# A change to a kernel

A Trainium2 kernel in raw Bass. Each change is traced through the code before it is run; then its result is given, and at the end why.

## The inputs

From the reference program:

~~~python
kernel_name = 'mk_conv_seq_d1_conv_nchw512_e7a863'
_drawn_inputs = setup_inputs
def setup_inputs(seed: int = 0):
    np.random.seed(seed)
    _w = jnp.asarray
    def _rec_inputs():
        import jax
        import jax.numpy as jnp
        _gk = jax.random.key(seed)
        x = -0.0001732 + 1 * jax.random.normal(jax.random.fold_in(_gk, 1), (4, 512, 48, 48), jnp.float32)
        return x
    x = _rec_inputs()
    def _L0_conv_setup():
        import jax, jax.numpy as jnp
        import numpy as np
        import math
        C = 512
        N_HEADS = 8
        N_GROUPS = 32
        EPS = 1e-05
        key = jax.random.key(seed)
        k1, k2, k3 = jax.random.split(key, 3)
        B, H, W = (4, 48, 48)
        x = jax.random.normal(k1, (B, C, H, W), dtype=jnp.float32)
        gn_w = jnp.ones((C,), jnp.float32)
        gn_b = jnp.zeros((C,), jnp.float32)
        qkv_w = jax.random.normal(k2, (3 * C, C), jnp.float32) * (1.0 / math.sqrt(C))
        qkv_b = jnp.zeros((3 * C,), jnp.float32)
        proj_w = jax.random.normal(k3, (C, C), jnp.float32) * (1.0 / math.sqrt(C))
        proj_b = jnp.zeros((C,), jnp.float32)
        return {'x': x, 'gn_w': gn_w, 'gn_b': gn_b, 'qkv_w': qkv_w, 'qkv_b': qkv_b, 'proj_w': proj_w, 'proj_b': proj_b}
    _L0_conv_all = _L0_conv_setup()
    _L0_conv_in = {k: v for k, v in _L0_conv_all.items() if k in ('gn_w', 'gn_b', 'qkv_w', 'qkv_b', 'proj_w', 'proj_b', )}
    del _L0_conv_all
    return {
        "x": x,
        "L0_conv_gn_w": _L0_conv_in["gn_w"],
        "L0_conv_gn_b": _L0_conv_in["gn_b"],
        "L0_conv_qkv_w": _L0_conv_in["qkv_w"],
        "L0_conv_qkv_b": _L0_conv_in["qkv_b"],
        "L0_conv_proj_w": _L0_conv_in["proj_w"],
        "L0_conv_proj_b": _L0_conv_in["proj_b"],
    }
def setup_inputs(seed=0):
    import zlib
    import numpy as np
    out = dict(_drawn_inputs(seed))
    spreads = {'L0_conv_gn_w': (1.0, 0.2),
     'L0_conv_gn_b': (0.0, 0.1),
     'L0_conv_qkv_b': (0.0, 0.1),
     'L0_conv_proj_b': (0.0, 0.1)}
    factors = {}
    for name, (base, spread) in spreads.items():
        noise = np.random.default_rng([zlib.crc32(name.encode()), seed]).standard_normal(out[name].shape)
        drawn = base * np.exp(spread * noise) if base else spread * noise
        out[name] = jnp.asarray(drawn.astype(out[name].dtype))
    for name, factor in factors.items():
        out[name] = (out[name] * factor).astype(out[name].dtype)
    return out
~~~

## The kernel

This version passes the check below. Parts that the changes do not touch are left out, as marked.

~~~python
import concourse.bass as bass
from concourse import mybir
from contextlib import ExitStack
def attention_block_program(nc, x, gn_w, gn_b, wqkv_t, bqk, bv, wproj_t, bproj, att, out):
    fp32 = mybir.dt.float32
    fp32r = mybir.dt.float32r
    ALU = mybir.AluOpType
    ACT = mybir.ActivationFunctionType
    AX = mybir.AxisListType
    B, C, T = x.shape
    H = 8
    D = C // H
    CT = C // 128
    GROUP = C // 32
    EPS = 1e-5
    QK_SCALE = float(D) ** -0.25
    PAIRS = H // 2
    N = 384
    QB = 2 * N
    BLOCKS = T // QB
    KT = T // 128
    CH = T // N
    STEPS = BLOCKS * KT
    PSTEPS = 2 * STEPS
    UNITS = KT * CH
    AUX_FIRST, AUX_LAST = 8, 47
    STATS_AT = 1
    NORM_AT, NORM_STEPS = 18, 7
    PIECES = 4
    VG = KT // 3
    RING = 6
    BATCH = 3
    BY_VECTOR = ((0, 1, 3, 5, 7, 12, 17), (0, 1, 9, 17), (0, 1, 9, 13, 15, 17))
    ADDED = tuple((tiles, tuple(kt for kt in range(KT) if kt not in tiles)) for tiles in BY_VECTOR)
    ADDS = tuple(tuple(len(tiles[e]) - 1 for tiles in ADDED) for e in range(2))
    FINS = 2 * BLOCKS
    PRIMED = 1
    PJ = CH * CT
    INNER, LAST, END = range(3)
    def plan(kind_of_pair):
        within, before, after = ([[] for _ in range(PSTEPS)] for _ in range(3))
        for par in range(2):
            t0 = par * STEPS
            more = not (kind_of_pair == END and par == 1)
            for c in range(CH if more else 0):
                before[t0 + 1 + c].append(("prep", c))
            for j in range(BLOCKS):
                t = t0 + (j + 1) * KT + (2 if j == BLOCKS - 1 else 3)
                if t < PSTEPS:
                    before[t].append(("finish", par * BLOCKS + j))
                    if j < BLOCKS - 1:
                        for i in range(PIECES):
                            before[t + 1 + i].append(("recip", (par * BLOCKS + j, i)))
            room = [(s, slot) for s in range(AUX_FIRST, AUX_LAST + 1) for slot in (within, before, after)
                    if slot is not after or not any(k == "recip" for k, _ in before[t0 + s])]
            for u in range(UNITS if more else 0):
                s, slot = room[u * len(room) // UNITS]
                slot[t0 + s].append(("aux", u))
            if more:
                before[t0 + AUX_LAST + 2].append(("maxrow", 0))
        if kind_of_pair != END:
            for g, t in enumerate((49, 50, 51, 52, 53, 53)):
                before[STEPS + t].append(("v", g))
        if kind_of_pair == LAST:
            for i in range(CT):
                for part in range(BLOCKS):
                    before[STATS_AT + (BLOCKS * i + part) // 2].append(("stats", (i, part)))
                    before[NORM_AT + NORM_STEPS * i + part].append(("normalize", (i, part)))
            before[10].append(("groupmean", 0))
            before[12].append(("groupvar", 0))
            before[13].append(("sqrt", 0))
            before[14].append(("coefs", 0))
        return within, before, after
    PLANS = [plan(kind) for kind in (INNER, LAST, END)]
    BANKS = 3
    FIRST_VG = UNITS // (VG - 2)
    POOLED = ("prep", "v", "aux", "maxrow", "finish", "groupmean", "groupvar")
    TAIL = ("finish", FINS - 1)
    def use_key(par, kind, i):
        return (par, kind, i) if kind in ("prep", "aux", "maxrow") else (kind, i)
    def deal(keys):
        return {k: (n % BANKS, n // BANKS) for n, k in enumerate(keys)}
    def pair_uses(kind_of_pair):
        within, before, after = PLANS[kind_of_pair]
        keys = [use_key(t // STEPS, kind, i) for t in range(PSTEPS)
                for kind, i in within[t] + before[t] + after[t] if kind in POOLED]
        return deal(keys + [TAIL])
    def first_units(c):
        return [u for u in range(UNITS) if max(u // CH * 128 // N, u % CH) == c]
    def first_uses():
        keys = [("groupmean", 0), ("groupvar", 0), ("bias", 0), ("prep", 0)]
        units = 0
        for c in range(CH):
            if c + 1 < CH:
                keys.append(("prep", c + 1))
            for u in first_units(c):
                keys.append(("aux", u))
                units += 1
                if units % FIRST_VG == FIRST_VG // 2 and units // FIRST_VG < VG - 2:
                    keys.append(("v", units // FIRST_VG))
        return deal(keys + [("v", VG - 2), ("maxrow", 0), ("v", VG - 1)])
    USES = [pair_uses(kind) for kind in (INNER, LAST, END)]
    FIRST_USES = first_uses()
    def uses_in(table, bank):
        return sum(1 for k, _ in table.values() if k == bank)
    def uses_before(bank, b, p):
        pair, last = uses_in(USES[INNER], bank), uses_in(USES[LAST], bank)
        return uses_in(FIRST_USES, bank) + b * ((PAIRS - 1) * pair + last) + p * pair
    def use(kp, b, p, key):
        bank, n = USES[kp][key]
        return bank, uses_before(bank, b, p) + n
    with ExitStack() as ctx:
        def sb(name, shape, dt=fp32):
            return ctx.enter_context(nc.sbuf_tensor(name, shape, dt))
        def sem(name):
            return ctx.enter_context(nc.semaphore(name))
        q_hi_hi = [sb(f"q_hi_hi{i}", [128, T], fp32r) for i in range(2)]
        q_lo_max = [sb(f"q_lo_max{i}", [D + 1, T], fp32r) for i in range(2)]
        k_hi_lo = [sb(f"k_hi_lo{i}", [128, T], fp32r) for i in range(2)]
        k_hi_one = [sb(f"k_hi_one{i}", [D + 1, T], fp32r) for i in range(2)]
        xn = sb("xn", [128, CT, T])
        xtile = sb("xtile", [128, T])
        v_even = sb("v_even", [128, KT, D])
        v_odd = sb("v_odd", [128, KT, D])
        v_odd_next = sb("v_odd_next", [128, KT, D])
        probs = sb("probs", [128, RING * QB])
        denom = sb("denom", [128, 2, 2, QB])
        qk_full = sb("qk_full", [D, 2, N])
        o_raw = sb("o_raw", [128, N])
        sums = sb("sums", [128, N])
        recip = sb("recip", [128, N])
        o_norm = sb("o_norm", [128, N])
        wqk = [sb(f"wqk{i}", [128, CT, 128]) for i in range(2)]
# ... lines 134 to 139 left out
        ones = sb("ones", [128, D])
        maxima = sb("maxima", [128, UNITS])
        neg_max = sb("neg_max", [128, KT])
        max_rows = sb("max_rows", [KT, 128], fp32r)
# ... lines 144 to 148 left out
        def cols(n):
            return small[:, CT * n:CT * (n + 1)]
# ... lines 151 to 154 left out
        def xres(i):
            return probs[:, 2 * QB * i:2 * QB * (i + 1)].rearrange("p (o n) -> p o n", n=N)
        proj_sb = denom[:, :, :, :].rearrange("p a e (h n) -> p (a e h) n", n=N)
        def chunk_of(buf):
            return buf[:, 0:CT * N].rearrange("p (k n) -> p k n", n=N)
        att_hi = [chunk_of(q_hi_hi[1]), chunk_of(k_hi_lo[1])]
        wproj_full = xtile[:, 0:CT * C].rearrange("p (k n) -> p k n", n=C)
        scores = ctx.enter_context(nc.psum_tensor("scores", [128, 2, 2, 512], fp32))
        oacc = ctx.enter_context(nc.psum_tensor("oacc", [128, 512], fp32))
        pool_banks = ctx.enter_context(nc.psum_tensor("pool_banks", [128, BANKS, 512], fp32))
# ... lines 165 to 172 left out
        consts_made = sem("consts_made")
# ... lines 174 to 185 left out
        hi_ready = sem("hi_ready")
        lo_ready = sem("lo_ready")
        q_copied = [sem(f"q_copied{i}") for i in range(CH)]
        k_copied = sem("k_copied")
# ... lines 190 to 194 left out
        probs_ready = sem("probs_ready")
# ... lines 196 to 211 left out
        def first_batch(k):
            return isinstance(k, int)
        def adder(t):
            return 0 if t % KT in ADDED[t // KT % BLOCKS][0] else 1
        def adds_before(e, j):
            return sum(ADDS[e]) * (j // BLOCKS) + sum(ADDS[e][:j % BLOCKS])
        def adds_in_pairs(e, g):
            return 2 * sum(ADDS[e]) * g
        def adds_by(t):
            e, j = adder(t), t // KT
            return adds_before(e, j) + max(1, ADDED[j % BLOCKS][e].index(t % KT))
        def wait_full(engine, u):
            engine.wait_ge(bank_full[u[0]], u[1] + 1)
        def wait_free(engine, u):
            engine.wait_ge(bank_free[u[0]], u[1] + 1)
        def pair_no(b, p):
            return b * PAIRS + p
        @block.sync
        def _(sp):
            def load_wqk(h, buf):
                src = wqkv_t.rearrange("(k c) h n -> c k h n", c=128)[:, :, bass.ds(h, 1), 0:2 * D]
                sp.dma_start(wqk[buf][:, :, :], src.rearrange("c k h n -> c k (h n)")).then_inc(wqk_in[buf], 16)
            def load_wv(p):
                for i in range(2):
                    src = wqkv_t.rearrange("(k c) h n -> c k h n", c=128)[:, :, bass.ds(2 * p + i, 1), 2 * D:3 * D]
                    sp.dma_start(wv[:, :, i * D:(i + 1) * D],
                                 src.rearrange("c k h n -> c k (h n)")).then_inc(wv_in, 16)
            def load_x(b, i, part):
                cs = slice(part * QB, (part + 1) * QB)
                sp.dma_start(xtile[:, cs], x[bass.ds(b, 1), i * 128:(i + 1) * 128, cs]
                             .rearrange("b c t -> (b c) t")).then_inc(x_in[part], 16)
            def copy_chunk(c, buf, n):
                cs = slice(c * N, (c + 1) * N)
                sp.wait_ge(hi_ready, n)
                sp.dma_start(q_hi_hi[buf][D:2 * D, cs].bitcast(fp32),
                             q_hi_hi[buf][0:D, cs].bitcast(fp32)).then_inc(q_copied[c], 16)
                sp.dma_start(k_hi_one[buf][0:D, cs].bitcast(fp32),
                             k_hi_lo[buf][0:D, cs].bitcast(fp32)).then_inc(k_copied, 16)
            def put_max_row(buf, u):
                wait_free(sp, u)
                sp.dma_start(q_lo_max[buf][D:D + 1, :].bitcast(fp32).rearrange("o (t q) -> o t q", q=128),
                             max_rows[:, :].bitcast(fp32)).then_inc(maxrow_in, 16)
            def stats_load(b, i, part, k):
                if i:
                    sp.wait_ge(stats_taken, BLOCKS * (CT * k + i - 1) + part + 1)
                load_x(b, i, part)
            def norm_load(b, i, part, k):
                if i:
                    sp.wait_ge(xn_ready, BLOCKS * (CT * k + i - 1) + part + 1)
                else:
                    sp.wait_ge(stats_taken, BLOCKS * (CT * k + CT - 1) + part + 1)
                load_x(b, i, part)
            def put_block(b, p, j, g):
                par, blk = j // BLOCKS, j % BLOCKS
                sp.wait_ge(o_normed, PRIMED + FINS * g + j + 1)
                for half in range(2):
                    q0 = blk * QB + half * N
                    dst = att[bass.ds(p, 1), par * D:(par + 1) * D, q0:q0 + N].rearrange("a c t -> (a c) t")
                    sp.dma_start(dst, o_norm[half * D:(half + 1) * D, :]).then_inc(att_out, 16)
            def pair(b, p, kp):
                g = pair_no(b, p)
                _, before, _ = PLANS[kp]
                nb = (b + 1) % B
                if kp == LAST:
# ... lines 276 to 278 left out
                for t in range(PSTEPS):
                    par = t // STEPS
                    if t % STEPS == 10 and kp != END:
                        if par == 0:
                            wait_full(sp, use(kp, b, p, (0, "prep", CH - 1)))
                            load_wqk(0 if kp == LAST else 2 * p + 2, 0)
                            load_wv(0 if kp == LAST else p + 1)
                        else:
                            wait_full(sp, use(kp, b, p, (1, "prep", CH - 1)))
                            load_wqk(1 if kp == LAST else 2 * p + 3, 1)
                    for kind, i in before[t]:
                        if kind == "prep":
                            copy_chunk(i, 1 - par, CH * (2 * g + par + 1) + i + 1)
                        elif kind == "maxrow":
                            put_max_row(1 - par, use(kp, b, p, (par, kind, i)))
                        elif kind == "finish":
                            put_block(b, p, i, g)
# ... lines 296 to 305 left out
            def load_att(b, tc):
                i = tc % 2
                sp.dma_start(att_in[i][:, :, :].bitcast(fp32), att[:, :, tc * N:(tc + 1) * N]
                             .rearrange("k c t -> c k t")).then_inc(att_back[i], 16)
            def chan(ap, b, tc):
                return ap[bass.ds(b, 1), :, tc * N:(tc + 1) * N].rearrange("b (k c) t -> c (b k) t", c=128)
# ... lines 312 to 346 left out
            def batch(b, last_kind):
                with sp.Fori(0, PAIRS - 1) as p:
                    pair(b, p, INNER)
                pair(b, PAIRS - 1, last_kind)
                projection(b)
# ... lines 352 to 362 left out
        def _(pe):
            mm = nc.tensor.matmul
            def bank_for(u):
                if not isinstance(u[1], int) or u[1] > 0:
                    pe.wait_ge(bank_free[u[0]], u[1])
                return pool_banks[:, u[0]]
            def filled(ins, u):
                ins.then_inc(bank_full[u[0]], 1)
            def prep(c, buf, u, wait_w):
                if c == 0:
                    pe.wait_ge(wqk_in[buf], wait_w)
                bank = bank_for(u)
                for k in range(CT):
                    last = mm(bank[:, 0:N], wqk[buf][:, k, :], xn[:, k, c * N:(c + 1) * N],
                              start=(k == 0), stop=(k == CT - 1))
                filled(last, u)
            def v_group(vg, u, wait_w):
                if vg == 0:
                    pe.wait_ge(wv_in, wait_w)
                bank = bank_for(u)
                for i in range(3):
                    tt = 3 * vg + i
                    for k in range(CT):
                        last = mm(bank[:, i * 128:(i + 1) * 128], xn[:, k, tt * 128:(tt + 1) * 128],
                                  wv[:, k, :], start=(k == 0), stop=(k == CT - 1))
                filled(last, u)
            def aux_unit(n, buf, head, u):
                qt, kc = n // CH, n % CH
                if head is None:
                    for c in range(CH):
                        if n == first_units(c)[0]:
                            pe.wait_ge(lo_ready, c + 1)
                            pe.wait_ge(q_copied[c], 16)
                else:
                    if qt == 0:
                        pe.wait_ge(lo_ready, CH * head + kc + 1)
                    if kc == 0 and qt % (N // 128) == 0:
                        pe.wait_ge(q_copied[qt * 128 // N], 16 * (head + 1))
                filled(mm(bank_for(u)[:, 0:N], q_hi_hi[buf][:, qt * 128:(qt + 1) * 128],
                          k_hi_lo[buf][:, kc * N:(kc + 1) * N], start=True, stop=True), u)
            def max_row(n, u):
                pe.wait_ge(neg_ready, n)
                filled(nc.tensor.transpose(bank_for(u)[0:KT, 0:128], neg_max[:, :], ident[:, :]), u)
            def group_mean(k, u):
                pe.wait_ge(stats_done, CT * (k + 1))
                filled(mm(bank_for(u)[:, 0:CT], groups[:, :], meanvar[:, :, 0], start=True, stop=True), u)
            def group_var(k, u):
                pe.wait_ge(dev_ready, k + 1)
                filled(mm(bank_for(u)[:, 0:CT], groups[:, :], tmp, start=True, stop=True), u)
            def finish(j, g, u):
                engines = (0, 1) if j == FINS - 1 else (1,)
                if j == FINS - 1:
                    for e in engines:
                        pe.wait_ge(added[e], PRIMED + adds_in_pairs(e, g) + adds_before(e, j + 1))
                else:
                    pe.wait_ge(merged, (FINS - 1) * g + j + 1)
                bank = bank_for(u)
                for e in engines:
                    for half in range(2):
                        last = mm(bank[half * D:(half + 1) * D, 0:N], ones[:, :],
                                  denom[:, j % 2, e, half * N:(half + 1) * N],
                                  start=(e == engines[0]), stop=(e == 1))
                filled(last, u)
            def make_scores(t, g, part):
                par, s = t // STEPS, t % STEPS
                blk, kt = s // KT, s % KT
                if part == 0:
                    pe.wait_ge(probs_ready, PRIMED + PSTEPS * g + max(0, t - 1))
                elif s == 0:
                    pe.wait_ge(maxrow_in, 16 * (2 * g + par + 1))
                    pe.wait_ge(k_copied, 16 * CH * (2 * g + par + 1))
                kk, qq = ((k_hi_lo, q_hi_hi), (k_hi_one, q_lo_max))[part]
                for half in range(2):
                    q0 = blk * QB + half * N
                    last = mm(scores[:, t % 2, half, 0:N], kk[par][:, kt * 128:(kt + 1) * 128],
                              qq[par][:, q0:q0 + N], start=(part == 0), stop=(part == 1))
                if part == 1:
                    last.then_inc(scores_full, 1)
            def make_pv(t, b, p):
                g = pair_no(b, p)
                par, s = t // STEPS, t % STEPS
                kt = s % KT
                if t == 0:
                    for k in range(BANKS):
# ... lines 447 to 450 left out
                if kt == 0:
                    pe.wait_ge(o_saved, PRIMED + FINS * g + t // KT)
                v = v_odd if par else v_even
                p0 = t % RING * QB
                for half in range(2):
                    last = mm(oacc[half * D:(half + 1) * D, 0:N], v[:, kt, :],
                              probs[:, p0 + half * N:p0 + (half + 1) * N], start=(kt == 0), stop=(kt == KT - 1))
                last.then_inc(pv_done, 1)
            def pair(b, p, kp):
                g = pair_no(b, p)
                within, before, after = PLANS[kp]
                pe.wait_ge(proj_saved, PRIMED + PJ * b)
                for t in range(PSTEPS):
                    par = t // STEPS
                    make_scores(t, g, 0)
                    for kind, i in within[t]:
                        behind(t, kind, i, b, p, kp)
                    make_scores(t, g, 1)
                    for kind, i in before[t]:
                        behind(t, kind, i, b, p, kp)
                    if t % BATCH == BATCH - 1 and t >= BATCH:
                        for tile in range(t - 2 * BATCH + 1, t - BATCH + 1):
                            make_pv(tile, b, p)
                    for kind, i in after[t]:
                        behind(t, kind, i, b, p, kp)
                for tile in range(PSTEPS - BATCH, PSTEPS):
                    make_pv(tile, b, p)
                finish(FINS - 1, g, use(kp, b, p, TAIL))
            def behind(t, kind, i, b, p, kp):
                par, g = t // STEPS, pair_no(b, p)
                if kind not in POOLED:
                    return
                u = use(kp, b, p, use_key(par, kind, i))
                if kind == "prep":
                    if kp == LAST and par == 1 and i == 0:
                        pe.wait_ge(xn_ready, BLOCKS * CT * (b + 2))
                    prep(i, 1 - par, u, 16 * (g + 2 if par else g + 1))
                elif kind == "v":
                    v_group(i, u, 32 * (g + 2))
                elif kind == "aux":
                    aux_unit(i, 1 - par, 2 * g + par + 1, u)
                elif kind == "maxrow":
                    max_row(2 * g + par + 2, u)
                elif kind == "finish":
                    finish(i, g, u)
                elif kind == "groupmean":
                    group_mean(b + 1, u)
                else:
                    group_var(b + 1, u)
            def projection(b):
                pe.wait_ge(wproj_lo_ready, 1)
                for tc in range(CH):
                    i = tc % 2
                    for low in range(2):
                        pe.wait_ge(att_lo_ready if low else att_hi_ready, CH * b + tc + 1)
                        products = ([(wproj_hi, att_in[i])] if low
                                    else [(wproj_hi, att_hi[i]), (wproj_lo, att_hi[i])])
                        for ot in range(CT):
                            n = tc * CT + ot
                            if not low and n >= 4:
                                pe.wait_ge(proj_saved, PRIMED + PJ * b + n - 3)
                            for w, a in products:
                                for k in range(CT):
                                    last = mm(scores[:, n // 2 % 2, n % 2, 0:N], w[:, k, ot * 128:(ot + 1) * 128],
                                              a[:, k, :], start=(not low and w is wproj_hi and k == 0),
                                              stop=(low == 1 and k == CT - 1))
                            if low:
                                last.then_inc(proj_full, 1)
            pe.sem_inc(pv_done, PRIMED)
            pe.wait_ge(consts_made, 7)
            group_mean(0, FIRST_USES["groupmean", 0])
            group_var(0, FIRST_USES["groupvar", 0])
            pe.wait_ge(wproj_in, 16)
            pe.wait_ge(consts_in, 80)
            bank = bank_for(FIRST_USES["bias", 0])
            for ot in range(CT):
                for k in range(CT):
                    last = mm(bank[:, ot:ot + 1], wproj_full[:, k, ot * 128:(ot + 1) * 128], bvs[:, k:k + 1],
                              start=(k == 0), stop=(k == CT - 1))
            filled(last, FIRST_USES["bias", 0])
            for key, u in FIRST_USES.items():
                kind, i = key
                if kind == "prep":
                    if i % 2 == 0:
                        pe.wait_ge(xn_ready, CT * (i // 2 + 1))
                    prep(i, 0, u, 16)
                elif kind == "v":
                    v_group(i, u, 32)
                elif kind == "aux":
                    aux_unit(i, 0, None, u)
                elif kind == "maxrow":
                    max_row(1, u)
            def batch(b, last_kind):
                with pe.Fori(0, PAIRS - 1) as p:
                    pair(b, p, INNER)
                pair(b, PAIRS - 1, last_kind)
                projection(b)
            with pe.Fori(0, B - 1) as b:
                batch(b, LAST)
            batch(B - 1, END)
        @block.scalar
        def _(act):
            a = nc.scalar.activation
            def prep(c, buf, u, heads, head):
                cs = slice(c * N, (c + 1) * N)
                bq, bk = head_bias[0:D, :], head_bias[D:2 * D, :]
                if c == 0:
                    a(head_bias[:, :], bqk_s[:, bass.ds(head, 1)], ACT.Copy).then_inc(bias_ready, 1)
                    act.wait_ge(bias_ready, heads + 1)
                wait_full(act, u)
                bank = pool_banks[:, u[0]]
                a(q_hi_hi[buf][0:D, cs], bank[0:D, 0:N], ACT.Identity, scale=QK_SCALE, bias=bq)
                a(k_hi_lo[buf][0:D, cs], bank[D:2 * D, 0:N], ACT.Identity, scale=QK_SCALE,
                  bias=bk).then_inc(hi_ready, 1)
                act.wait_ge(lo_ready, CH * heads + c)
                a(qk_full[:, 0, :], bank[0:D, 0:N], ACT.Identity, scale=QK_SCALE, bias=bq)
                a(qk_full[:, 1, :], bank[D:2 * D, 0:N], ACT.Identity, scale=QK_SCALE,
                  bias=bk).then_inc(bank_free[u[0]], 1)
            def v_group(vg, u, copied):
                wait_full(act, u)
                if vg == 0 and copied is not None:
                    act.wait_ge(v_odd_ready, copied)
                m = pool_banks[:, u[0], 0:3 * 128].rearrange("p (t h c) -> p h t c", t=3, h=2)
                a(v_odd_next[:, 3 * vg:3 * vg + 3, :], m[:, 1], ACT.Copy)
                a(v_even[:, 3 * vg:3 * vg + 3, :], m[:, 0], ACT.Copy).then_inc(bank_free[u[0]], 1)
            def max_row(u, rows_sent):
                wait_full(act, u)
                if rows_sent is not None:
                    act.wait_ge(maxrow_in, rows_sent)
                a(max_rows[:, :], pool_banks[0:KT, u[0], 0:128], ACT.Copy).then_inc(bank_free[u[0]], 1)
            def save_sums(j, g, u):
                wait_full(act, u)
                act.wait_ge(o_normed, PRIMED + FINS * g + j)
                a(sums[:, :], pool_banks[:, u[0], 0:N], ACT.Copy).then_inc(bank_free[u[0]], 1)
            def sqrt(u):
                wait_free(act, u)
                a(root, gvar, ACT.Sqrt).then_inc(root_ready, 1)
            def normalize(i, part, k):
                cs = slice(part * QB, (part + 1) * QB)
                tile = xn[:, i, cs]
                if not first_batch(k):
                    tile = xtile[:, cs]
                    act.wait_ge(x_in[part], 16 * (2 * CT * (k - 1) + CT + i + 1))
                act.wait_ge(coefs_ready, k + 1)
                a(xn[:, i, cs], tile, ACT.Identity, scale=next_a[:, i:i + 1],
                  bias=next_b[:, i:i + 1]).then_inc(xn_ready, 1)
            def save_o(j, g):
                act.wait_ge(pv_done, PRIMED + PSTEPS * g + KT * (j + 1))
                act.wait_ge(o_normed, PRIMED + FINS * g + j)
                a(o_raw[:, :], oacc[:, 0:N], ACT.Copy).then_inc(o_saved, 1)
            def att_high(b, tc):
                i = tc % 2
                act.wait_ge(att_back[i], 16 * (CH // 2 * b + tc // 2 + 1))
                a(att_hi[i], att_in[i][:, :, :].bitcast(fp32), ACT.Copy).then_inc(att_hi_ready, 1)
            def pair(b, p, kp):
                g = pair_no(b, p)
                _, before, _ = PLANS[kp]
                for t in range(PSTEPS):
# ... lines 609 to 620 left out
                    if t == 3:
                        for k in range(BANKS):
                            act.wait_ge(bank_free[k], uses_before(k, b, p))
                        a(v_odd[:, :, :], v_odd_next[:, :, :], ACT.Copy).then_inc(v_odd_ready, 1)
                    for kind, i in before[t]:
                        u = use(kp, b, p, use_key(par, kind, i)) if kind in POOLED else None
                        if kind == "prep":
                            head = (0 if kp == LAST else 2 * p + 2) if par else 2 * p + 1
                            prep(i, 1 - par, u, 2 * g + par + 1, head)
                        elif kind == "v":
                            v_group(i, u, g + 1)
# ... lines 632 to 635 left out
                        elif kind == "sqrt":
                            sqrt(use(kp, b, p, ("groupvar", 0)))
                        elif kind == "normalize":
                            if i == (0, 0):
                                wait_full(act, use(kp, b, p, (0, "prep", CH - 1)))
                            normalize(*i, b + 1)
                    if t > KT and t % KT == BATCH - 1:
                        save_o(t // KT - 1, g)
                if kp != INNER:
                    att_high(b, 0)
                save_o(FINS - 1, g)
                save_sums(FINS - 1, g, use(kp, b, p, TAIL))
            def projection(b):
                att_high(b, 1)
                act.wait_ge(res_coefs_ready, b + 1)
                for n in range(PJ):
                    act.wait_ge(proj_full, PJ * b + n + 1)
                    if n >= 8:
                        act.wait_ge(out_ready, PRIMED + PJ * b + n - 7)
                    a(proj_sb[:, n % 8, :], scores[:, n // 2 % 2, n % 2, 0:N], ACT.Identity,
                      bias=res_b[:, n % CT:n % CT + 1]).then_inc(proj_saved, 1)
                    if n % CT == CT - 1 and n // CT + 2 < CH:
                        att_high(b, n // CT + 2)
            for s in (probs_ready, o_saved, proj_saved):
                act.sem_inc(s, PRIMED)
            sqrt(FIRST_USES["groupvar", 0])
            for part in range(BLOCKS):
                for i in range(CT):
                    normalize(i, part, 0)
            act.wait_ge(consts_made, 8)
            for (kind, i), u in FIRST_USES.items():
                if kind == "prep":
                    prep(i, 0, u, 0, 0)
                elif kind == "v":
                    v_group(i, u, None)
                    if i == 0:
                        act.wait_ge(wproj_in, 16)
                        a(wproj_hi[:, :, :], wproj_full, ACT.Copy).then_inc(wproj_hi_ready, 1)
                elif kind == "maxrow":
                    max_row(u, None)
            def batch(b, last_kind):
                for i in range(2):
                    act.wait_ge(stored[i], PRIMED + 16 * (CH // 2) * b)
                with act.Fori(0, PAIRS - 1) as p:
                    pair(b, p, INNER)
                pair(b, PAIRS - 1, last_kind)
                projection(b)
            with act.Fori(0, B - 1) as b:
                batch(b, LAST)
            batch(B - 1, END)
        @block.vector
        def _(dve):
            v = nc.vector
            NORM_LINKS = 7
            def low_parts(c, buf, u):
                cs = slice(c * N, (c + 1) * N)
                wait_free(dve, u)
                v.tensor_tensor(q_lo_max[buf][0:D, cs], qk_full[:, 0, :], q_hi_hi[buf][0:D, cs].bitcast(fp32),
                                ALU.subtract)
                v.tensor_tensor(k_hi_lo[buf][D:2 * D, cs], qk_full[:, 1, :], k_hi_lo[buf][0:D, cs].bitcast(fp32),
                                ALU.subtract).then_inc(lo_ready, 1)
            def unit_max(n, u, heads_done):
                wait_full(dve, u)
                if n == 0 and heads_done is not None:
                    dve.wait_ge(neg_ready, heads_done)
                v.tensor_reduce(maxima[:, n:n + 1], pool_banks[:, u[0], 0:N], AX.X, ALU.max)\
                 .then_inc(bank_free[u[0]], 1)
            def negate_max(last_unit, last_row):
                wait_free(dve, last_unit)
                if last_row is not None:
                    wait_full(dve, last_row)
                v.tensor_reduce(neg_max[:, :], maxima[:, :].rearrange("p (q c) -> p q c", c=CH), AX.X,
                                ALU.max, negate=True).then_inc(neg_ready, 1)
            def take_stats(i, part, k):
                if first_batch(k):
                    tile = xn[:, i, :]
                    if part == 0:
                        dve.wait_ge(x0_in[i], 16)
                else:
                    tile = xtile[:, :]
                    dve.wait_ge(x_in[part], 16 * (2 * CT * (k - 1) + i + 1))
                if part == 0 and (i or not first_batch(k)):
                    dve.wait_ge(stats_done, CT * k + i)
                for c in range(2 * part, 2 * part + 2):
                    last = v.bn_stats(stats[:, c, :], tile[:, c * N:(c + 1) * N])
                last.then_inc(stats_taken, 1)
                if part == BLOCKS - 1:
                    dve.wait_ge(stats_taken, BLOCKS * (CT * k + i + 1))
                    v.memset(spare[:, :], 0.0)
                    v.bn_aggr(meanvar[:, i, :], stats[:, :, :]).then_inc(stats_done, 1)
            def link(ins, n):
                ins.then_inc(chain, 1)
                dve.wait_ge(chain, n)
            def deviations(k, u):
                at = NORM_LINKS * k
                wait_full(dve, u)
                if not first_batch(k):
                    dve.wait_ge(coefs_ready, k)
                v.tensor_tensor(dev, meanvar[:, :, 0], pool_banks[:, u[0], 0:CT], ALU.subtract)
                v.tensor_copy(gmean, pool_banks[:, u[0], 0:CT]).then_inc(bank_free[u[0]], 1)
                wait_free(dve, u)
                link(v.tensor_tensor(inv, dev, dev, ALU.mult), at + 1)
                v.tensor_tensor(tmp, inv, meanvar[:, :, 1], ALU.add).then_inc(dev_ready, 1)
            def group_variance(u):
                wait_full(dve, u)
                v.tensor_scalar_add(gvar, pool_banks[:, u[0], 0:CT], EPS).then_inc(bank_free[u[0]], 1)
# ... lines 742 to 773 left out
            def take_recip(j, g, u, pieces, of):
# ... lines 775 to 780 left out
                if i == of - 1:
# ... lines 782 to 784 left out
                    dve.wait_ge(att_out, PRIMED + 32 * (FINS * g + j))
                    v.tensor_tensor(o_norm[:, :], o_raw[:, :], recip[:, :], ALU.mult).then_inc(o_normed, 1)
            def att_low(b, tc):
                i = tc % 2
                dve.wait_ge(att_hi_ready, CH * b + tc + 1)
                v.tensor_tensor(att_in[i][:, :, :], att_in[i][:, :, :].bitcast(fp32), att_hi[i].bitcast(fp32),
                                ALU.subtract).then_inc(att_lo_ready, 1)
            def pair(b, p, kp):
                g = pair_no(b, p)
                within, before, after = PLANS[kp]
                for t in range(PSTEPS):
                    par = t // STEPS
                    done = 2 * g + par + 1
                    for kind, i in within[t] + before[t]:
                        if kind == "aux":
                            unit_max(i, use(kp, b, p, (par, kind, i)), done)
                        elif kind == "maxrow":
                            negate_max(use(kp, b, p, (par, "aux", UNITS - 1)),
                                       use(kp, b, p, (0, "maxrow", 0)) if par else None)
                    add(t, g)
                    for kind, i in before[t]:
                        u = use(kp, b, p, use_key(par, kind, i)) if kind in POOLED else None
                        if kind == "prep":
                            low_parts(i, 1 - par, u)
                        elif kind == "finish" and i % BLOCKS == BLOCKS - 1:
                            take_recip(i, g, u, (0,), 1)
                        elif kind == "recip":
                            j, piece = i
                            take_recip(j, g, use(kp, b, p, ("finish", j)), (piece,), PIECES)
                        elif kind == "stats":
                            take_stats(*i, b + 1)
# ... lines 816 to 819 left out
                        elif kind == "coefs":
                            coefs(b + 1)
                    for _, i in after[t]:
                        unit_max(i, use(kp, b, p, (par, "aux", i)), done)
                if kp != INNER:
                    att_low(b, 0)
                take_recip(FINS - 1, g, use(kp, b, p, TAIL), (0,), 1)
            def projection(b):
                att_low(b, 1)
                for n in range(PJ):
                    tc, ot = n // CT, n % CT
                    i = tc % 2
                    if ot == 0 and 0 < tc < CH - 1:
                        att_low(b, tc + 1)
                    if ot == 0:
                        dve.wait_ge(xres_in[i], 16 * (CH // 2 * b + tc // 2 + 1))
                    dve.wait_ge(proj_saved, PRIMED + PJ * b + n + 1)
                    tile = xres(i)[:, ot, :]
                    v.scalar_tensor_tensor(tile, tile, res_a[:, ot:ot + 1], proj_sb[:, n % 8, :],
                                           ALU.mult, ALU.add).then_inc(out_ready, 1)
            for s in (added[0], o_normed, out_ready):
                dve.sem_inc(s, PRIMED)
            v.memset(ones[:, :], 1.0).then_inc(consts_made, 1)
            for i in range(2):
                v.memset(k_hi_one[i][D:D + 1, :].bitcast(fp32), 1.0).then_inc(consts_made, 1)
            for i in range(CT):
                for part in range(BLOCKS):
                    take_stats(i, part, 0)
            deviations(0, FIRST_USES["groupmean", 0])
            group_variance(FIRST_USES["groupvar", 0])
            dve.wait_ge(consts_in, 80)
            v.tensor_scalar(bqk_s[:, :], bqk_s[:, :], QK_SCALE, None, ALU.mult).then_inc(consts_made, 1)
            coefs(0)
            u = FIRST_USES["bias", 0]
            wait_full(dve, u)
            v.tensor_tensor(pb, pb, pool_banks[:, u[0], 0:CT], ALU.add).then_inc(bank_free[u[0]], 1)
            for (kind, i), u in FIRST_USES.items():
                if kind == "prep":
                    low_parts(i, 0, u)
                elif kind == "aux":
                    unit_max(i, u, None)
            negate_max(FIRST_USES["aux", UNITS - 1], None)
            dve.wait_ge(wproj_hi_ready, 1)
            v.tensor_tensor(wproj_lo[:, :, :], wproj_full, wproj_hi[:, :, :].bitcast(fp32),
                            ALU.subtract).then_inc(wproj_lo_ready, 1)
            def batch(b, last_kind):
                dve.wait_ge(coefs_ready, b + 1)
                dve.wait_ge(out_ready, PRIMED + PJ * b)
                dve.wait_ge(proj_saved, PRIMED + PJ * b)
                wait_free(dve, FIRST_USES["bias", 0])
                v.tensor_copy(res_a, next_a)
                v.tensor_tensor(res_b, next_b, pb, ALU.add).then_inc(res_coefs_ready, 1)
                with dve.Fori(0, PAIRS - 1) as p:
                    pair(b, p, INNER)
                pair(b, PAIRS - 1, last_kind)
                projection(b)
# ... lines 876 to 879 left out
        def _(pool):
# ... lines 881 to 899 left out
            def merge(j, g):
                pool.wait_ge(added[0], PRIMED + adds_in_pairs(0, g) + adds_before(0, j + 1))
                pool.wait_ge(added[1], PRIMED + adds_in_pairs(1, g) + adds_before(1, j + 1))
                gp.tensor_tensor(denom[:, j % 2, 1, :], denom[:, j % 2, 1, :], denom[:, j % 2, 0, :],
                                 ALU.add).then_inc(merged, 1)
            def pair(b, p, kp):
                g = pair_no(b, p)
                pool.wait_ge(out_ready, PRIMED + PJ * b)
                pool.wait_ge(o_normed, PRIMED + FINS * g)
                for t in range(PSTEPS):
                    add(t, g)
                    if t and t % KT == 0:
                        merge(t // KT - 1, g)
# ... lines 913 to 916 left out
            gp.affine_select(out=ident[:, :], in_=ident[:, :], compare_op=ALU.not_equal, fill=1.0,
                             base=0, pattern=[[-1, 128]], channel_multiplier=1).then_inc(consts_made, 2)
            gv = groups[:, :].rearrange("p (g c) -> p g c", c=GROUP)
            gp.affine_select(out=gv, in_=gv, compare_op=ALU.is_ge, fill=0.0, base=0,
# ... lines 921 to 923 left out
            gp.affine_select(out=gv, in_=gv, compare_op=ALU.is_ge, fill=0.0, base=GROUP - 1,
                             pattern=[[GROUP, 128 // GROUP], [0, GROUP]], channel_multiplier=-1)\
              .then_inc(consts_made, 2)
            def batch(b, last_kind):
                with pool.Fori(0, PAIRS - 1) as p:
                    pair(b, p, INNER)
                pair(b, PAIRS - 1, last_kind)
# ... lines 931 to 933 left out
def kernel(**inputs):
# ... lines 935 to 939 left out
    B, C, HH, WW = x.shape
    H, CT = 8, C // 128
    D = C // H
    bqkv = np.asarray(inputs["L0_conv_qkv_b"]).reshape(H, 3 * D)
    def columns(v):
        return np.ascontiguousarray(np.asarray(v).reshape(CT, 128).T)
# ... lines 946 to 957 left out
    aps = {n: nc.dram_tensor(n, v.shape, mybir.dt.from_np(v.dtype), kind="ExternalInput").ap()
           for n, v in arrays.items()}
    att = nc.dram_tensor("att", (CT, 128, HH * WW), fp32, kind="Internal").ap()
    out = nc.dram_tensor("out", (B, C, HH * WW), fp32, kind="ExternalOutput").ap()
# ... lines 962 to 965 left out
~~~

## The check

Each version is built for the chip and then run in the instruction-level simulator with its race detector on. The run must end, and the outputs must be finite and agree with the reference within bounds. A version can fail by a data race, a semaphore race, a deadlock, NaN or inf, wrong values, a read of memory that it has not written, or a refusal by the build. The simulator fills memory that was never written with NaN and refuses most reads of bytes that still belong to an earlier tile.

## Change 1, to the kernel above

~~~diff
--- before.py
+++ after.py
@@ -23,7 +23,7 @@
     STEPS = BLOCKS * KT
     PSTEPS = 2 * STEPS
     UNITS = KT * CH
-    AUX_FIRST, AUX_LAST = 8, 47
+    AUX_FIRST, AUX_LAST = 9, 49
     STATS_AT = 1
     NORM_AT, NORM_STEPS = 18, 7
     PIECES = 4
@@ -51,10 +51,10 @@
                     if j < BLOCKS - 1:
                         for i in range(PIECES):
                             before[t + 1 + i].append(("recip", (par * BLOCKS + j, i)))
-            room = [(s, slot) for s in range(AUX_FIRST, AUX_LAST + 1) for slot in (within, before, after)
-                    if slot is not after or not any(k == "recip" for k, _ in before[t0 + s])]
+            room = [(s, slot) for s in range(AUX_FIRST, AUX_LAST + 1) for slot in (before, after)
+                    if slot is not after or s % BATCH == BATCH - 1]
             for u in range(UNITS if more else 0):
-                s, slot = room[u * len(room) // UNITS]
+                s, slot = room[u // 2 * len(room) // (UNITS // 2)]
                 slot[t0 + s].append(("aux", u))
             if more:
                 before[t0 + AUX_LAST + 2].append(("maxrow", 0))
@@ -115,9 +115,9 @@
         def sem(name):
             return ctx.enter_context(nc.semaphore(name))
         q_hi_hi = [sb(f"q_hi_hi{i}", [128, T], fp32r) for i in range(2)]
-        q_lo_max = [sb(f"q_lo_max{i}", [D + 1, T], fp32r) for i in range(2)]
+        q_max_lo = [sb(f"q_max_lo{i}", [128, T], fp32r) for i in range(2)]
         k_hi_lo = [sb(f"k_hi_lo{i}", [128, T], fp32r) for i in range(2)]
-        k_hi_one = [sb(f"k_hi_one{i}", [D + 1, T], fp32r) for i in range(2)]
+        k_one_hi = [sb(f"k_one_hi{i}", [128, T], fp32r) for i in range(2)]
         xn = sb("xn", [128, CT, T])
         xtile = sb("xtile", [128, T])
         v_even = sb("v_even", [128, KT, D])
@@ -245,11 +245,11 @@
                 sp.wait_ge(hi_ready, n)
                 sp.dma_start(q_hi_hi[buf][D:2 * D, cs].bitcast(fp32),
                              q_hi_hi[buf][0:D, cs].bitcast(fp32)).then_inc(q_copied[c], 16)
-                sp.dma_start(k_hi_one[buf][0:D, cs].bitcast(fp32),
+                sp.dma_start(k_one_hi[buf][D:2 * D, cs].bitcast(fp32),
                              k_hi_lo[buf][0:D, cs].bitcast(fp32)).then_inc(k_copied, 16)
             def put_max_row(buf, u):
                 wait_free(sp, u)
-                sp.dma_start(q_lo_max[buf][D:D + 1, :].bitcast(fp32).rearrange("o (t q) -> o t q", q=128),
+                sp.dma_start(q_max_lo[buf][0:1, :].bitcast(fp32).rearrange("o (t q) -> o t q", q=128),
                              max_rows[:, :].bitcast(fp32)).then_inc(maxrow_in, 16)
             def stats_load(b, i, part, k):
                 if i:
@@ -386,20 +386,25 @@
                         last = mm(bank[:, i * 128:(i + 1) * 128], xn[:, k, tt * 128:(tt + 1) * 128],
                                   wv[:, k, :], start=(k == 0), stop=(k == CT - 1))
                 filled(last, u)
-            def aux_unit(n, buf, head, u):
+            def first_aux_unit(n, u):
                 qt, kc = n // CH, n % CH
-                if head is None:
-                    for c in range(CH):
-                        if n == first_units(c)[0]:
-                            pe.wait_ge(lo_ready, c + 1)
-                            pe.wait_ge(q_copied[c], 16)
-                else:
-                    if qt == 0:
-                        pe.wait_ge(lo_ready, CH * head + kc + 1)
-                    if kc == 0 and qt % (N // 128) == 0:
-                        pe.wait_ge(q_copied[qt * 128 // N], 16 * (head + 1))
-                filled(mm(bank_for(u)[:, 0:N], q_hi_hi[buf][:, qt * 128:(qt + 1) * 128],
-                          k_hi_lo[buf][:, kc * N:(kc + 1) * N], start=True, stop=True), u)
+                for c in range(CH):
+                    if n == first_units(c)[0]:
+                        pe.wait_ge(lo_ready, c + 1)
+                        pe.wait_ge(q_copied[c], 16)
+                filled(mm(bank_for(u)[:, 0:N], q_hi_hi[0][0:D, qt * 128:(qt + 1) * 128],
+                          k_hi_lo[0][0:D, kc * N:(kc + 1) * N], start=True, stop=True), u)
+            def aux_pair(n, buf, head, uses):
+                qt, kc = n // CH, n % CH
+                if n == 0:
+                    pe.wait_ge(lo_ready, CH * (head + 1))
+                    pe.wait_ge(k_copied, 16 * CH * (head + 1))
+                if kc == 0 and qt % (N // 128) == 0:
+                    pe.wait_ge(q_copied[qt * 128 // N], 16 * (head + 1))
+                banks = [bank_for(u) for u in uses]
+                for i, (kk, rows) in enumerate(((k_hi_lo, slice(0, D)), (k_one_hi, slice(D, 2 * D)))):
+                    filled(mm(banks[i][:, 0:N], q_hi_hi[buf][rows, qt * 128:(qt + 1) * 128],
+                              kk[buf][rows, (kc + i) * N:(kc + i + 1) * N], start=True, stop=True), uses[i])
             def max_row(n, u):
                 pe.wait_ge(neg_ready, n)
                 filled(nc.tensor.transpose(bank_for(u)[0:KT, 0:128], neg_max[:, :], ident[:, :]), u)
@@ -431,7 +436,7 @@
                 elif s == 0:
                     pe.wait_ge(maxrow_in, 16 * (2 * g + par + 1))
                     pe.wait_ge(k_copied, 16 * CH * (2 * g + par + 1))
-                kk, qq = ((k_hi_lo, q_hi_hi), (k_hi_one, q_lo_max))[part]
+                kk, qq = ((k_hi_lo, q_hi_hi), (k_one_hi, q_max_lo))[part]
                 for half in range(2):
                     q0 = blk * QB + half * N
                     last = mm(scores[:, t % 2, half, 0:N], kk[par][:, kt * 128:(kt + 1) * 128],
@@ -488,7 +493,8 @@
                 elif kind == "v":
                     v_group(i, u, 32 * (g + 2))
                 elif kind == "aux":
-                    aux_unit(i, 1 - par, 2 * g + par + 1, u)
+                    if i % 2 == 0:
+                        aux_pair(i, 1 - par, 2 * g + par + 1, (u, use(kp, b, p, use_key(par, kind, i + 1))))
                 elif kind == "maxrow":
                     max_row(2 * g + par + 2, u)
                 elif kind == "finish":
@@ -517,7 +523,7 @@
                             if low:
                                 last.then_inc(proj_full, 1)
             pe.sem_inc(pv_done, PRIMED)
-            pe.wait_ge(consts_made, 7)
+            pe.wait_ge(consts_made, 9)
             group_mean(0, FIRST_USES["groupmean", 0])
             group_var(0, FIRST_USES["groupvar", 0])
             pe.wait_ge(wproj_in, 16)
@@ -537,7 +543,7 @@
                 elif kind == "v":
                     v_group(i, u, 32)
                 elif kind == "aux":
-                    aux_unit(i, 0, None, u)
+                    first_aux_unit(i, u)
                 elif kind == "maxrow":
                     max_row(1, u)
             def batch(b, last_kind):
@@ -662,7 +668,7 @@
             for part in range(BLOCKS):
                 for i in range(CT):
                     normalize(i, part, 0)
-            act.wait_ge(consts_made, 8)
+            act.wait_ge(consts_made, 10)
             for (kind, i), u in FIRST_USES.items():
                 if kind == "prep":
                     prep(i, 0, u, 0, 0)
@@ -690,7 +696,7 @@
             def low_parts(c, buf, u):
                 cs = slice(c * N, (c + 1) * N)
                 wait_free(dve, u)
-                v.tensor_tensor(q_lo_max[buf][0:D, cs], qk_full[:, 0, :], q_hi_hi[buf][0:D, cs].bitcast(fp32),
+                v.tensor_tensor(q_max_lo[buf][D:2 * D, cs], qk_full[:, 0, :], q_hi_hi[buf][0:D, cs].bitcast(fp32),
                                 ALU.subtract)
                 v.tensor_tensor(k_hi_lo[buf][D:2 * D, cs], qk_full[:, 1, :], k_hi_lo[buf][0:D, cs].bitcast(fp32),
                                 ALU.subtract).then_inc(lo_ready, 1)
@@ -841,7 +847,8 @@
                 dve.sem_inc(s, PRIMED)
             v.memset(ones[:, :], 1.0).then_inc(consts_made, 1)
             for i in range(2):
-                v.memset(k_hi_one[i][D:D + 1, :].bitcast(fp32), 1.0).then_inc(consts_made, 1)
+                v.memset(k_one_hi[i][0:D, :].bitcast(fp32), 1.0).then_inc(consts_made, 1)
+                v.memset(q_max_lo[i][0:D, :].bitcast(fp32), 0.0).then_inc(consts_made, 1)
             for i in range(CT):
                 for part in range(BLOCKS):
                     take_stats(i, part, 0)
~~~

### Trace

1. The diff, hunk by hunk.
 - `AUX_FIRST, AUX_LAST` go from 8, 47 to 9, 49. This moves the aux steps and, through `AUX_LAST + 2`, maxrow.
 - `room` keeps only `before` and some `after` slots, and two units share a slot.
 - `q_lo_max` [65, T] becomes `q_max_lo` [128, T]; `k_hi_one` becomes `k_one_hi` [128, T].
 - Sync: the k copy goes to rows 64..127, the max row to row 0.
 - PE: `aux_unit` splits into `first_aux_unit` (K=64) and `aux_pair` (two K=64 products, two pool banks), with a new `k_copied` wait.
 - `make_scores` part 1 takes the new tensors, and `behind` calls `aux_pair` for even i.
 - `consts_made` thresholds 7 and 8 become 9 and 10.
 - Vector: `low_parts` writes q_lo to rows 64..127; four memsets replace two.

2. Constants: T=2304, N=384, BLOCKS=3, KT=18, CH=6, STEPS=54, PSTEPS=108, UNITS=108, D=64. Steps 9..49 give 41 `before` slots. `s % BATCH == 2` gives 11, 14, ..., 47, which is 13 `after` slots. `len(room)` is 54 and `UNITS // 2` is 54, so the index is exactly `u // 2`. Units 0,1 go to before[9], units 4,5 to before[11], 6,7 to after[11], and 106,107 to before[49]. Every slot holds one even unit and its successor.

3. Are the two uses of a pair neighbours in the bank deal? `keys` walks `within + before + after`, and both units are appended consecutively to one list. Groupmean, groupvar and v are appended later. They therefore get n and n+1: different banks mod 3. `use_key(par, kind, i + 1)` exists because i is even and at most 106. With CH=6 and even n, kc is 0, 2 or 4, so `kc + i` stays in the same qt and reaches at most 5.

4. Can waiting for both banks before either product deadlock? The pair n, n+1 waits for uses n-3 and n-2, both older than the pair. At after[11], n-2 is the first unit of before[11], which Vector reduces ahead of `add(11)`. At before[12], the second wait needs the first unit of after[11], reduced at the end of Vector's step 11. That follows `add(11)`, which takes no probabilities on Vector, since 11 is not in `BY_VECTOR[0]`. `add` is partly left out; its printed callers keep this order. No printed cycle.

5. Does a finish bank block the pair behind it? At before[21] the order is finish n, aux n+1, n+2. The following use n+3 needs finish freed. `save_sums` on Scalar does `.then_inc(bank_free[u[0]], 1)` and waits only for `o_normed` of the block before, normalized long ago. The recip pieces at 22..25 do not hold the bank by this printed release. The old exclusion of `after` slots beside recips is thus not needed for order; `take_recip` itself is partly left out.

6. LAST plan. before[10] is aux, aux, groupmean; before[12] is aux, aux, groupvar. Stats end at step 1+11//2=6, so `stats_done` is reachable. Vector reduces the aux units of step 10, then runs `deviations`, which frees the groupmean bank. The pair at after[11] holds n+3, which needs that release: already behind it on Vector. groupvar waits for `dev_ready` from step 10. Closed.

7. Maxrow now sits at before[51] and before[105]. Unit 107 is at step 49, so `negate_max` follows it and `wait_free(dve, last_unit)` covers the last write. For par 0, PE reads the row at t=54 behind `maxrow_in`; Scalar and Sync reach step 51 earlier. For par 1, before[105] is maxrow then v 2, the same order on PE and Scalar, and bank numbers follow it. `finish` 2 at 56 and the preps at 55..60 do not cross it.

8. The new wait `k_copied >= 96 * (head + 1)` at n=0, step 9. The first pair has head=1: 192. Sync issues the copies of chunk c at step 1+c, the last at 6, behind `hi_ready`. On par 1, Sync's put_block(2) at step 56 comes between chunk copies. It waits for Vector's step 56, ahead of Vector's step 63 where aux begins. For LAST, the printed `stats_load` waits on stats from earlier Vector work; the rest of Sync's step is left out. Could another head's copies fill the count? The next head's preps on PE follow these aux units, so only 12 heads-worth chunks, 6 x 16 x 2, exist at that point (that is, 12 chunk copies over two heads). The total is full only when all have landed, as the Trainium skill's DMA page asks.

9. Who writes each aux operand? Rows 0:64 of `q_hi_hi` and `k_hi_lo` come from Scalar's prep. `lo_ready >= CH*(head+1)` stands after all six. Rows 64:128 of `k_one_hi` are the k_hi copy under step 8's wait. Rows 64:128 of `q_hi_hi` are guarded by `q_copied[qt*128//N]` at qt = 0, 3, ..., 15. `first_aux_unit` reads only rows 0:64 of buffer 0, under `lo_ready >= c+1`, where c is the maximum of both chunks.

10. Is the pair legal? Both operands of each product share rows 0:64 or 64:128. The tensor-engine page of the Trainium skill allows row starts at 32-multiples and lets the products run concurrently. The PSUM page forbids different row tiles in one bank at once; here `banks[0]` and `banks[1]` differ, and each bank's next write waits for its release. Output is 384 fp32, within a bank. `start=True` clears only its own bank's bits.

11. Values. The aux product drops q_hi·k_lo, leaving q_hi·k_hi. It feeds only `neg_max`, a softmax shift shared by all keys and by the denominator, so the shift cancels. The tiny change cannot overflow the exponential.

12. Scores part 1: rows 0:64 are ones times `q_max_lo`, where row 0 is the negative maximum and rows 1..63 are zero; rows 64:128 are k_hi times q_lo. The sum equals the old K=65 product. Are all rows written? The memsets cover 0:64 on both buffers, `low_parts` and the copies cover the rest chunk by chunk. The vector write to partition 64 from inputs at partition 0 has both inputs in one quadrant.

13. Row 0 is written by memset, then by DMA. PE waits for `consts_made` 9 before any transpose; the transpose leads through Scalar to `put_max_row`, so the memset is ordered first. The later overwrite of a buffer follows prep products issued after the last scores reading it, and the PSUM page has matmuls completing in order.

14. Counts: ones 1, four memsets 4, Pool 2+2: 9. The scaled `bqk_s` adds the tenth, and it follows `group_variance`, which needs PE past its wait for 9, so it cannot fill the nine. Scalar's 10 is then exact. Pool's own left-out lines are unchanged.

15. Space: a tensor of fewer partitions already reserves its bytes on all 128, so 9216 bytes per partition stay the same. `att_hi` aliases only `q_hi_hi[1]` and `k_hi_lo[1]`; last-pair par 1 aux uses buffer 0, so it does not meet that alias.

16. Weighing: no fault follows from the printed lines. The riskiest new access is the odd product's read of `k_one_hi[buf][D:2D]`, closed by `pe.wait_ge(k_copied, 16 * CH * (head + 1))`. Remaining doubt lies in builder handling of fp32r row tiles and the left-out Sync lines. The forecast is a pass.

Verdict before the run: it passes the check (chance of passing: 86 in 100).

### Result

The version passed the check. It also gave the right result on a Trainium2 chip.

## Why change 1 passed

A near version failed with a data race:

~~~text
RaceCondition: Single-core race (core 0)
READ(q_hi_hi0) without proper synchronization with prior op WRITE(q_hi_hi0) that updates q_copied0 to 16, but this READ only waited on q_copied0 >= 0. The prior op is SDMA packets on HWDGE queue of SP (qSPDynamicHW) engines 0,1,2,3,4,5,6,7,8,9,10,11,12,13,14,15 (#14 on engine 0).
Prior Instruction I-70 :  SP DMACopy wait:S[hi_ready]>=1 out=[dt.float32@q_hi_hi0_set+147456:[[2304, 64], [1, 384]]] in=[dt.float32@q_hi_hi0_set:[[2304, 64], [1, 384]]] queue=qSPDynamicHW mode=Copy oob_is_err=True cce_op=AluOpType.bypass single_packet=False ant_dge_precooked=False  update:S[q_copied0]+=16
[cut]
~~~

From that version to this one:

~~~diff
--- before.py
+++ after.py
@@ -392,4 +392,5 @@
                     if n == first_units(c)[0]:
                         pe.wait_ge(lo_ready, c + 1)
+                        pe.wait_ge(q_copied[c], 16)
                 filled(mm(bank_for(u)[:, 0:N], q_hi_hi[0][0:D, qt * 128:(qt + 1) * 128],
                           k_hi_lo[0][0:D, kc * N:(kc + 1) * N], start=True, stop=True), u)
~~~

It could most easily have broken in part 0 of `make_scores` for the first head. At `t == 0` it multiplies all 128 rows of `q_hi_hi[0]` by `k_hi_lo[0]`. Rows 64 to 127 arrive by the Sync DMA that increments `q_copied[c]`. `make_scores` never waits on `q_copied`, and its `maxrow_in` and `k_copied` waits belong to part 1.

For this head the only printed PE wait on those copies is `pe.wait_ge(q_copied[c], 16)` in `first_aux_unit`. Its own product now reads rows 0:D only, so the wait looks spare; it guards the later scores. Each of the six chunks has a first unit, so all six waits run. For later heads `aux_pair` waits for `16 * (head + 1)` before their scores.

The near version lacks only that line. Its message names the write of I-70, at offset 147456 = 64 × 2304, so rows 64 to 127 of `q_hi_hi0`, and a read that waited only on `q_copied0 >= 0`. The reader is cut off. It is likely part 0 of the first scores, because `first_aux_unit` does not touch those rows.

The deciding rule is in the Trainium skill's DMA page: once a DMA's full increment has arrived, its data has landed; the message shows that this read only waited on `q_copied0 >= 0`.

The trace in hindsight. The pass was foreseen, but the trace missed the deciding place. Step 9 stopped at `first_aux_unit` "reads only rows 0:64"; that is true, yet part 0 of `make_scores` reads all 128 rows, and no step asked what orders its first read after the q copy. Step 16 named the odd product's `k_one_hi` read as riskiest, while the near version's race is on `q_hi_hi0`.

Step 5 is false in "waits only for `o_normed`": `save_sums` has two waits, the first being `wait_full(act, u)`. The bank's release still holds.

Steps 4, 5 and 8 leaned on left-out parts, and step 11 gave no bound for "cannot overflow". The result settles the doubts over fp32r row tiles and left-out Sync lines for this version.

To carry over. When a product is narrowed to fewer rows and its DMA wait looks unneeded, check whether later reads of the full rows on the same engine rely on that wait, above all in the first pass before a loop.
